# A change to a kernel

A Trainium2 kernel in Tile for eight cores. Each change is traced through the code before it is run; then its result is given, and at the end why.

## The inputs

From the reference program:

~~~python
kernel_name = 'mk_adj_resnorm_d1_adj_r2_e8f7cf'
~~~

The reference program's inputs, by name, type and shape, before any split over the cores:

~~~text
x: bfloat16 [32, 256, 384]
adj: bfloat16 [32, 256, 256]
L0_gnn_wq: bfloat16 [384, 384]
L0_gnn_bq: bfloat16 [384]
L0_gnn_wk: bfloat16 [384, 384]
L0_gnn_bk: bfloat16 [384]
L0_gnn_wv: bfloat16 [384, 384]
L0_gnn_bv: bfloat16 [384]
L0_gnn_wo: bfloat16 [384, 384]
L0_gnn_bo: bfloat16 [384]
L0_gnn_w1: bfloat16 [384, 1536]
L0_gnn_b1: bfloat16 [1536]
L0_gnn_w2: bfloat16 [1536, 384]
L0_gnn_b2: bfloat16 [384]
L0_gnn_alpha1: bfloat16 [384]
L0_gnn_gamma1: bfloat16 [384]
L0_gnn_alpha2: bfloat16 [384]
L0_gnn_gamma2: bfloat16 [384]
~~~

## The kernel

This version passes the check below.

~~~python
from concourse import mybir
from concourse.libnrt import PhysicalAddress, get_fabric, logical_to_physical_core_id
BF = mybir.dt.bfloat16
F32 = mybir.dt.float32
ACT = mybir.ActivationFunctionType
ALU = mybir.AluOpType
NB, T, D, H, DH, F = 4, 256, 384, 8, 48, 1536
TOK = NB * T
SCALE = DH ** -0.5
ORDERED = {mybir.EngineType.PE, mybir.EngineType.Activation, mybir.EngineType.DVE, mybir.EngineType.Pool}
OUT_WEIGHT = 1500
PRIORITY = ()
SUM_MIN, SUM_MAX, ADJ_MAX = 1e-12, 1e30, 40.0
class Op:
    pass
class Schedule:
    def __init__(self):
        self.ops, self.spec, self.tiles, self.arrival, self.order = [], {}, {}, {}, []
    def op(self, eng, dur, fn, reads, writes, uses=(), table=None, boost=0):
        o = Op()
        o.eng, o.dur, o.fn, o.reads, o.writes, o.table, o.boost = eng, dur, fn, list(reads), list(writes), table, boost
        o.temps = [k for k in dict.fromkeys([*reads, *writes, *uses])]
        self.ops.append(o)
    def prepare(self):
        ops = self.ops
        writers, users = {}, {}
        for i, o in enumerate(ops):
            o.i = i
            o.temps = [k for k in o.temps if k in self.spec]
            for k in o.temps:
                users.setdefault(k, []).append(i)
            for k in o.writes:
                writers.setdefault(k, []).append(i)
        for o in ops:
            o.pre = {w for k in o.reads for w in writers.get(k, ()) if w != o.i}
            o.ready0 = max([self.arrival.get(k, 0) for k in o.reads] + [0])
        phases = sorted({o.table for o in ops if o.table is not None})
        for a, b in zip(phases, phases[1:]):
            last = {o.i for o in ops if o.table == a}
            feed = {j for i in last for j in ops[i].pre if ops[j].eng == "PE"}
            for o in ops:
                if o.table == b:
                    o.pre |= last
                    for j in list(o.pre):
                        if ops[j].eng == "PE":
                            ops[j].pre |= feed
        self.post = [[] for _ in ops]
        for o in ops:
            for p in o.pre:
                self.post[p].append(o.i)
        rank = [None] * len(ops)
        def longest(i):
            if rank[i] is None:
                rank[i] = ops[i].dur + 100 + ops[i].boost + max([longest(j) for j in self.post[i]] + [0])
            return rank[i]
        for i in range(len(ops)):
            longest(i)
        self.users, self.phases = users, phases
        return rank
    def place(self, rank):
        ops, users, post = self.ops, self.users, self.post
        free = {o.eng: 0 for o in ops}
        end = [None] * len(ops)
        ready = [o.ready0 for o in ops]
        held, left, rings = {}, {k: len(u) for k, u in users.items()}, {}
        waiting = [len(o.pre) for o in ops]
        avail = {i for i in range(len(ops)) if not waiting[i]}
        loaded = self.phases[0]
        self.order = []
        while avail:
            best = {}
            for i in avail:
                o = ops[i]
                t = max(free[o.eng], ready[i])
                need = {}
                for k in o.temps:
                    if k not in held:
                        tag, bufs = self.spec[k][3:5]
                        ring = rings.setdefault(tag, [])
                        j = len(ring) + need.get(tag, 0) - bufs
                        need[tag] = need.get(tag, 0) + 1
                        if j >= 0:
                            if j >= len(ring) or ring[j][0] is None:
                                t = None
                                break
                            t = max(t, ring[j][0] + 110)
                if t is None:
                    continue
                if o.table not in (None, loaded):
                    t += 1300
                best.setdefault(o.eng, []).append((t, -rank[i], i))
            if not best:
                return None
            choice = None
            for l in best.values():
                t0 = min(l)[0]
                r, t, i = min((r, t, i) for t, r, i in l if t <= t0 + 60)
                if choice is None or t < choice[0]:
                    choice = t, i
            t, i = choice
            o = ops[i]
            if o.table is not None:
                loaded = o.table
            for k in o.temps:
                if k not in held:
                    held[k] = [None]
                    rings[self.spec[k][3]].append(held[k])
            o.start = t
            end[i] = free[o.eng] = t + o.dur
            for k in o.temps:
                left[k] -= 1
                if not left[k]:
                    held[k][0] = max(end[u] for u in users[k])
            self.order.append(i)
            avail.discard(i)
            for j in post[i]:
                lag = 200 if o.eng == "PE" and ops[j].eng != "PE" else 120
                ready[j] = max(ready[j], end[i] + lag)
                waiting[j] -= 1
                if not waiting[j]:
                    avail.add(j)
        return max(end)
    def in_order(self):
        for o in self.ops:
            o.temps = [k for k in o.temps if k in self.spec]
        self.order = list(range(len(self.ops)))
    def position(self, key):
        return next(n for n, i in enumerate(self.order) if key in self.ops[i].writes)
    def emit(self, a, b):
        for i in self.order[a:b]:
            o = self.ops[i]
            for k in o.temps:
                if k not in self.tiles:
                    pool, shape, dt, tag, bufs = self.spec[k]
                    self.tiles[k] = pool.tile(shape, dt, name="t_" + k.replace(".", "_"), tag=tag, bufs=bufs)
            o.fn()
def input_shard_spec():
    c = ("core_a", "core_b", "hbm")
    return {"x": (c, None, None), "adj": (c, None, None)}
def kernel(tc, ins, outs):
    nc = tc.nc
    out = outs[0]
    g = {k[7:]: v for k, v in ins.items() if k.startswith("L0_gnn_")}
    x, adj = ins["x"], ins["adj"]
    xf = x[:, :, :].rearrange("b t d -> (b t) d")
    with (
        tc.sbuf_pool(name="const", bufs=1) as cp,
        tc.sbuf_pool(name="work", bufs=2) as wp,
        tc.psum_pool(name="psA", bufs=2) as psA,
        tc.psum_pool(name="psB", bufs=2) as psB,
        tc.psum_pool(name="psT", bufs=2) as psT,
    ):
        xt = cp.tile([128, 8, D], BF, name="xt")
        wqk = wp.tile([128, 2, 3, D], BF, name="wqk", tag="pT")
        wq, wk = wqk[:, 0], wqk[:, 1]
        wv = cp.tile([128, 3, D], BF, name="wv")
        wo = cp.tile([128, 3, D], BF, name="wo")
        w1 = cp.tile([128, 3, F], BF, name="w1")
        w2 = cp.tile([128, 12, D], BF, name="w2")
        ad = cp.tile([128, NB, 2, T], BF, name="ad")
        R = cp.tile([8, 128], BF, name="R")
        R2 = cp.tile([18, 128], BF, name="R2")
        warm = cp.tile([128, 512], BF, name="warm")
        eps = cp.tile([128, 2], F32, name="eps")
        ident = cp.tile([128, 128], BF, name="ident")
        ones = cp.tile([128, 128], BF, name="ones")
        wqp = cp.tile([128, 3, H, 64], BF, name="wqp")
        wkp = cp.tile([128, 3, H, 64], BF, name="wkp")
        va = cp.tile([128, 8, H, 50], BF, name="va")
        mhalf = cp.tile([128, 2], F32, name="mhalf")
        kw = {k: g[k][:, :].rearrange("(c p) f -> p c f", p=128) for k in ("wq", "wk", "wv", "wo", "w1", "w2")}
        xk = xf.rearrange("(n p) d -> p n d", p=128)
        nc.vector.memset(warm[:], 0.0)
        nc.vector.memset(R[:], 0.0)
        nc.gpsimd.memset(ones[:], 1.0)
        for i, (v_, e_) in enumerate((("bq", nc.sync), ("bk", nc.scalar))):
            e_.dma_start(out=R[4 * i:4 * i + 4, :].rearrange("q (j e) -> q j e", j=2)[:, :, 0:DH],
                         in_=g[v_][:].rearrange("(q j d) -> q j d", q=4, j=2))
        nc.sync.dma_start(out=xt[:, 0:4], in_=xk[:, 0:4])
        nc.scalar.dma_start(out=wq, in_=kw["wq"])
        nc.sync.dma_start(out=wk, in_=kw["wk"])
        nc.gpsimd.affine_select(out=ident[:], in_=ones[:], compare_op=ALU.is_equal, fill=0.0,
                                base=0, pattern=[[-1, 128]], channel_multiplier=1)
        for (v_, a, n) in (("bv", 8, 3), ("gamma1", 11, 3), ("b1", 14, 12)):
            nc.gpsimd.dma_start(out=R2[a - 8:a - 8 + n, :], in_=g[v_][:].rearrange("(n p) -> n p", p=128))
        nc.sync.dma_start(out=wv[:], in_=kw["wv"])
        nc.sync.dma_start(out=ad[:, 0:2], in_=adj[0:2, :, :].rearrange("b (n p) k -> p b n k", p=128))
        nc.sync.dma_start(out=xt[:, 4:8], in_=xk[:, 4:8])
        nc.sync.dma_start(out=ad[:, 2:4], in_=adj[2:4, :, :].rearrange("b (n p) k -> p b n k", p=128))
        nc.sync.dma_start(out=wo[:], in_=kw["wo"])
        rows = {}
        def load_row(v_):
            t_ = cp.tile([128, D], BF, name="r_" + v_)
            nc.sync.dma_start(out=t_[:], in_=g[v_][:].unsqueeze(0).broadcast_to([128, D]))
            rows[v_] = t_
        for v_ in ("bo", "alpha1", "gamma1", "b2"):
            load_row(v_)
        nc.sync.dma_start(out=w1[:], in_=kw["w1"])
        for v_ in ("alpha2", "gamma2"):
            load_row(v_)
        nc.sync.dma_start(out=w2[:], in_=kw["w2"])
        nc.vector.memset(wqp[:, :, :, DH:64], 0.0)
        nc.vector.memset(wkp[:, :, :, DH:64], 0.0)
        nc.vector.memset(va[:, :, :, DH:DH + 1], 1.0)
        nc.vector.memset(mhalf[:], -0.5)
        nc.vector.memset(eps[:, 0:1], 1e-6)
        nc.vector.memset(eps[:, 1:2], 1e-5)
        cols = cp.tile([128, 8], F32, name="cols")
        cols2 = cp.tile([128, 18], F32, name="cols2")
        bqs = cp.tile([128, 4], F32, name="bqs")
        bvb = cp.tile([128, 3, 128], BF, name="bvb")
        qT = [cp.tile([128, 4, 512], BF, name=f"qT{i}") for i in range(2)]
        kT = [cp.tile([128, 4, 512], BF, name=f"kT{i}") for i in range(2)]
        ea = [cp.tile([128, 2, T], BF, name=f"ea{b}") for b in range(NB)]
        recips = cp.tile([128, 8, H], F32, name="recips")
        xT = [cp.tile([128, 3, 512], BF, name=f"xT{i}") for i in range(2)]
        x1T = [cp.tile([128, 3, 512], BF, name=f"x1T{i}") for i in range(2)]
        xb = [cp.tile([128, D], BF, name=f"xb{i}") for i in range(8)]
        x1b = xb
        xg = [cp.tile([128, D], BF, name=f"xg{i}") for i in range(8)]
        every = cp.tile([128, 56, D], BF, name="every")
        mine = cp.tile([128, 8, D], BF, name="mine")
        junk = cp.tile([128, 1], F32, name="junk")
        bad = cp.tile([128, 1], F32, name="bad")
        bads = cp.tile([128, 8, 1], F32, name="bads")
        badi = cp.tile([128, 1], mybir.dt.int32, name="badi")
        rbo = cp.tile([128, D], BF, name="rbo")
        PE, AC, DV, PO = "PE", "ACT", "DVE", "POOL"
        sch = Schedule()
        cur = [sch]
        class Tiles:
            def __getitem__(self, k):
                return cur[0].tiles[k]
        tl = Tiles()
        def op(*a_, **k_):
            cur[0].op(*a_, **k_)
        def temp(key, pool, shape, dt, tag, bufs):
            cur[0].spec[key] = (pool, shape, dt, tag, bufs)
        for k, t in dict(x0=3200, wq=4050, wk=5000, R=5200, wv=5900, ad0=6700, x1=7900, ad1=8700, wo=9600, R2=9700,
                         bo=9900, alpha1=10200, gamma1=10500, b2=10800, w1=14400, alpha2=14700, gamma2=15000,
                         w2=18600).items():
            sch.arrival[k] = t
        def matmuls(lst):
            for dst, l, r, st, sp in lst:
                nc.tensor.matmul(dst, l, r, start=st, stop=sp)
        def warm_up(k):
            temp("warm", psA, [128, 2, 512], F32, "s", 2)
            op(PE, 3000, lambda: matmuls([(tl["warm"][:, i % 2, :], warm[:, 0:128], warm[:], True, True)
                                          for i in range(k)]), (), ["warm"], boost=1e9)
        def setup():
            op(DV, 369, lambda: nc.vector.tensor_copy(wqp[:, :, :, 0:DH], wq.rearrange("p c (h e) -> p c h e", h=H)),
               ["wq"], ["wqp"])
            op(DV, 369, lambda: nc.vector.tensor_copy(wkp[:, :, :, 0:DH], wk.rearrange("p c (h e) -> p c h e", h=H)),
               ["wk"], ["wkp"])
            temp("c1", psT, [128, 8], BF, "tp", 2)
            op(PE, 30, lambda: nc.tensor.transpose(tl["c1"][:], R[:], ident[0:8, 0:8]), ["R"], ["c1"])
            def f():
                nc.vector.tensor_copy(cols[:], tl["c1"][:])
                nc.vector.tensor_scalar(bqs[:], cols[:, 0:4], SCALE, None, ALU.mult)
            op(DV, 200, f, ["c1"], ["cols"])
            temp("c2", psT, [128, 18], BF, "tp", 2)
            op(PE, 30, lambda: nc.tensor.transpose(tl["c2"][:], R2[:], ident[0:18, 0:18]), ["R2"], ["c2"])
            def f2():
                nc.vector.tensor_copy(cols2[:], tl["c2"][:])
                nc.vector.tensor_copy(bvb[:], tl["c2"][:, 0:3].unsqueeze(2).broadcast_to([128, 3, 128]))
            op(DV, 600, f2, ["c2"], ["cols2"])
            temp("rc", psB, [128, D], F32, "mm", 2)
            op(PE, 592, lambda: matmuls([(tl["rc"][:], bvb[:, c, :], wo[:, c, :], c == 0, c == 2) for c in range(3)]),
               ["cols2", "wo"], ["rc"])
            op(DV, 469, lambda: nc.vector.tensor_tensor(rbo[:], tl["rc"][:], rows["bo"][:], ALU.add), ["rc", "bo"], ["rbo"])
        def residual(n):
            op(PO, 864, lambda: nc.gpsimd.tensor_tensor(xb[n][:], xt[:, n], rbo[:], ALU.add), [f"x{n // 4}", "rbo"], [f"xb{n}"])
        def x_transpose(n):
            t = f"xt{n}"
            temp(t, psT, [128, 3, 128], BF, "tp", 2)
            def f():
                for c in range(3):
                    nc.tensor.transpose(tl[t][:, c, :], xt[:, n, c * 128:(c + 1) * 128], ident[:])
            op(PE, 230, f, [f"x{n // 4}"], [t])
            dst = xT[n // 4][:, :, (n % 4) * 128:(n % 4 + 1) * 128]
            if n % 2:
                op(AC, 371, lambda: nc.scalar.copy(dst, tl[t][:]), [t], [f"xT{n}"])
            else:
                op(DV, 265, lambda: nc.vector.tensor_copy(dst, tl[t][:]), [t], [f"xT{n}"])
            residual(n)
            op(PO, 864, lambda: nc.gpsimd.tensor_tensor(xg[n][:], xt[:, n], rows["gamma2"][:], ALU.add),
               [f"x{n // 4}", "gamma2"], [f"xg{n}"])
        def adj_transpose(b):
            t = f"at{b}"
            temp(t, psT, [128, 2, 2, 128], BF, "tp", 2)
            def f():
                for kt in range(2):
                    for qt in range(2):
                        nc.tensor.transpose(tl[t][:, kt, qt, :], ad[:, b, qt, kt * 128:(kt + 1) * 128], ident[:])
            op(PE, 256, f, [f"ad{b // 2}"], [t])
            op(AC, 478, lambda: nc.scalar.activation(ea[b][:], tl[t][:].rearrange("p k n t -> p k (n t)"), ACT.Exp),
               [t], [f"ea{b}"], table=0)
        def qk(hf, pr):
            t = f"qk{hf}{pr}"
            temp(t, psA, [128, 2, 512], F32, "s", 2)
            for i, (w_, k) in enumerate(((wqp, "wqp"), (wkp, "wkp"))):
                op(PE, 790, lambda i=i, w_=w_: matmuls([
                    (tl[t][:, i, :], w_[:, c, 2 * pr:2 * pr + 2, :].rearrange("p h e -> p (h e)"), xT[hf][:, c, :],
                     c == 0, c == 2) for c in range(3)]), [f"xT{n}" for n in range(4 * hf, 4 * hf + 4)] + [k], [t, f"{t}.{i}"])
            op(AC, 571, lambda: nc.scalar.activation(qT[hf][:, pr], tl[t][:, 0, :], ACT.Identity, bias=bqs[:, pr:pr + 1],
                                                     scale=SCALE), [f"{t}.0", "cols"], [f"qT{hf}{pr}"], uses=[t])
            op(DV, 658, lambda: nc.vector.tensor_scalar(kT[hf][:, pr], tl[t][:, 1, :], cols[:, 4 + pr:5 + pr], None,
                                                        ALU.add), [f"{t}.1", "cols"], [f"kT{hf}{pr}"], uses=[t])
        def vproj(n):
            t = f"v{n}"
            temp(t, psB, [128, D], F32, "mm", 2)
            op(PE, 592, lambda: matmuls([(tl[t][:], xT[n // 4][:, c, (n % 4) * 128:(n % 4 + 1) * 128], wv[:, c, :],
                                          c == 0, c == 2) for c in range(3)]), [f"xT{n}", "wv"], [t])
            op(AC, 400, lambda: nc.scalar.copy(va[:, n, :, 0:DH], tl[t][:].rearrange("p (h e) -> p h e", h=H)),
               [t], [f"va{n}"])
        def scores(b, pr):
            t, e, p = f"s{b}{pr}", f"e{b}{pr}", f"pT{b}"
            o = b % 2 * T
            temp(t, psA, [128, 2, 512], F32, "s", 2)
            temp(e, wp, [128, 2, 512], BF, "e_", 2)
            temp(p, wp, [128, H, 2, T], BF, "pT", 2)
            q_, k_ = qT[b // 2], kT[b // 2]
            op(PE, 380, lambda: matmuls([
                (tl[t][:, j, kt * 256:(kt + 1) * 256], k_[64 * j:64 * j + 64, pr, o + kt * 128:o + kt * 128 + 128],
                 q_[64 * j:64 * j + 64, pr, o:o + T], True, True) for kt in range(2) for j in range(2)]),
               [f"qT{b // 2}{pr}", f"kT{b // 2}{pr}"], [t])
            op(AC, 904, lambda: nc.scalar.activation(tl[e][:], tl[t][:], ACT.Exp), [t], [e], table=(0, 0, 2, 4)[b])
            op(DV, 602, lambda: nc.vector.tensor_tensor(
                tl[p][:, 2 * pr:2 * pr + 2].rearrange("p j k t -> p j (k t)"), tl[e][:],
                ea[b][:].rearrange("p k t -> p (k t)").unsqueeze(1).broadcast_to([128, 2, 512]), ALU.mult),
               [e, f"ea{b}"], [p])
        def rstd(src, key, out, scale, e, act):
            temp("v" + out, wp, [128, 1], F32, "rv", 4)
            temp(out, wp, [128, 1], F32, "rr", 4)
            v_ = "v" + out
            if act:
                op(AC, 188, lambda: nc.scalar.activation(tl[v_][:], src(), ACT.Sqrt, bias=eps[:, e:e + 1], scale=scale),
                   [key], [v_], table=6)
                op(DV, 75, lambda: nc.vector.reciprocal(tl[out][:], tl[v_][:]), [v_], [out])
            else:
                def f():
                    nc.gpsimd.tensor_scalar(tl[v_][:], src(), scale, (1e-6, 1e-5)[e], ALU.mult, ALU.add)
                    nc.gpsimd.tensor_tensor(tl[out][:], tl[v_][:], mhalf[:, 0:1], ALU.pow)
                op(PO, 700, f, [key], [out], uses=[v_])
        def square_sum(y, q, w):
            temp("q" + w, wp, [128, D], BF, "sq", 2)
            temp(w, wp, [128, 1], F32, "ssq", 4)
            op(AC, 506, lambda: nc.scalar.activation(tl["q" + w][:], tl[y][:], ACT.Square, accum_out=tl[w][:]),
               [y], ["q" + w, w])
        def attend(n):
            b, qt = n // 2, n % 2
            p, pc, c_, ct, tp1, tp2, po, y, xn = (f"{k}{n}" for k in
                                                  ("pT", "pc", "ctx", "ctxT", "tpa", "tpb", "po", "y", "xn"))
            p = f"pT{b}"
            temp(pc, psB, [128, H, 49], F32, "mm", 2)
            temp(c_, wp, [128, H, DH], BF, "ctx", 3)
            op(PE, 560, lambda: matmuls([
                (tl[pc][:, h, :], tl[p][:, h, kt, qt * 128:(qt + 1) * 128], va[:, 2 * b + kt, h, 0:49], kt == 0, kt == 1)
                for h in range(H) for kt in range(2)]), [p, f"va{2 * b}", f"va{2 * b + 1}"], [pc])
            def f():
                rs = recips[:, n, :]
                nc.vector.reciprocal(rs, tl[pc][:, :, 48])
                nc.vector.tensor_tensor(tl[c_][:], tl[pc][:, :, 0:DH], rs.unsqueeze(2).broadcast_to([128, H, DH]), ALU.mult)
            op(DV, 750, f, [pc], [c_, f"rec{n}"])
            temp(tp1, psT, [128, 3, 128], BF, "tp", 2)
            temp(ct, wp, [128, 3, 128], BF, "ctxT", 3)
            def f2():
                c2 = tl[c_][:].rearrange("p h e -> p (h e)")
                for c in range(3):
                    nc.tensor.transpose(tl[tp1][:, c, :], c2[:, c * 128:(c + 1) * 128], ident[:])
            op(PE, 230, f2, [c_], [tp1])
            op(AC, 371, lambda: nc.scalar.copy(tl[ct][:], tl[tp1][:]), [tp1], [ct])
            temp(po, psB, [128, D], F32, "mm", 2)
            temp(y, wp, [128, D], BF, "y", 3)
            op(PE, 592, lambda: matmuls([(tl[po][:], tl[ct][:, c, :], wo[:, c, :], c == 0, c == 2) for c in range(3)]),
               [ct, "wo"], [po])
            op(DV, 469, lambda: nc.vector.tensor_tensor(tl[y][:], tl[po][:], xb[n][:], ALU.add), [po, f"xb{n}"], [y])
            square_sum(y, None, f"ssa{n}")
            rstd(lambda: tl[f"ssa{n}"][:], f"ssa{n}", f"ra{n}", 1.0 / D, 0, False)
            temp(xn, wp, [128, D], BF, "xn", 3)
            op(DV, 529, lambda: nc.vector.scalar_tensor_tensor(tl[xn][:], tl[y][:], tl[f"ra{n}"][:], rows["alpha1"][:],
                                                               ALU.mult, ALU.mult), [y, f"ra{n}", "alpha1"], [xn])
            x1 = f"x1_{n}"
            temp(x1, wp, [128, D], BF, "x1", 3)
            op(DV, 269, lambda: nc.vector.tensor_tensor(tl[x1][:], tl[xn][:], rows["gamma1"][:], ALU.add),
               [xn, "gamma1"], [x1])
            op(PO, 864, lambda: nc.gpsimd.tensor_tensor(x1b[n][:], tl[x1][:], rows["b2"][:], ALU.add), [x1, "b2"], [f"x1b{n}"])
            temp(tp2, psT, [128, 3, 128], BF, "tp", 2)
            def f3():
                for c in range(3):
                    nc.tensor.transpose(tl[tp2][:, c, :], tl[x1][:, c * 128:(c + 1) * 128], ident[:])
            op(PE, 230, f3, [x1], [tp2])
            op(AC, 371, lambda: nc.scalar.copy(x1T[n // 4][:, :, (n % 4) * 128:(n % 4 + 1) * 128], tl[tp2][:]),
               [tp2], [f"x1T{n}"])
        GROUPS = ((0, 1), (2, 3), (4, 5), (6, 7))
        def ff1(gr):
            w = 128 * len(GROUPS[gr])
            k = 1024 // w
            h = f"hT{gr}"
            temp(h, wp, [128, 12, w], BF, "hT", 2)
            src = x1T[gr // 2][:, :, gr % 2 * 256:(gr % 2 + 1) * 256]
            u = 512 // w
            def part(t, m0):
                for m in range(m0, m0 + u):
                    matmuls([(tl[t][:, m % k, :], w1[:, c, m * 128:(m + 1) * 128], src[:, c], c == 0, c == 2)
                             for c in range(3)])
            for m0 in range(0, 12, u):
                t = f"f{gr}_{m0 // k}"
                if m0 % k == 0:
                    temp(t, psA, [128, k, w], F32, "s", 2)
                op(PE, 790, lambda t=t, m0=m0: part(t, m0),
                   [f"x1T{n}" for n in GROUPS[gr]] + ["w1"], [f"{t}.{m0}"], uses=[t])
                for m in range(m0, m0 + u):
                    op(AC, 571 if w == 512 else 358, lambda m=m, t=t: nc.scalar.activation(
                        tl[h][:, m, :], tl[t][:, m % k, :], ACT.Silu, bias=cols2[:, 6 + m:7 + m]),
                       [f"{t}.{m0}", "cols2"], [h, f"{h}.{m}"], uses=[t], table=(1, 3, 5, 5)[gr])
        def ff2(n):
            gr, i = n // 2, n % 2
            h, pz, y2, v1, v, st, mv = f"hT{gr}", f"pz{n}", f"y2{n}", f"va2_{n}", f"vv{n}", f"st{n}", f"mv{n}"
            temp(pz, psB, [128, D], F32, "mm", 2)
            op(PE, 2370, lambda: matmuls([(tl[pz][:], tl[h][:, m, i * 128:(i + 1) * 128], w2[:, m, :], m == 0, m == 11)
                                          for m in range(12)]), [h, "w2"], [pz])
            for k, tag in ((y2, "y2"), (v1, "v1"), (v, "v")):
                temp(k, wp, [128, D], BF, tag, 2)
            act = n > 5
            op(DV, 469, lambda: nc.vector.tensor_tensor(tl[y2][:], tl[pz][:], x1b[n][:], ALU.add),
               [pz, f"x1b{n}"], [y2])
            square_sum(y2, None, f"ssb{n}")
            rstd(lambda: tl[f"ssb{n}"][:], f"ssb{n}", f"rb{n}", 1.0 / D, 0, act)
            op(DV, 269, lambda: nc.vector.tensor_tensor(tl[v1][:], tl[y2][:], rows["alpha2"][:], ALU.mult), [y2, "alpha2"], [v1])
            op(DV, 529, lambda: nc.vector.scalar_tensor_tensor(tl[v][:], tl[v1][:], tl[f"rb{n}"][:], xg[n][:], ALU.mult, ALU.add),
               [v1, f"rb{n}", f"xg{n}"], [v])
            temp(st, wp, [128, 6], F32, "st", 2)
            temp(mv, wp, [128, 2], F32, "mv", 3)
            def f():
                nc.vector.bn_stats(tl[st][:], tl[v][:])
                nc.vector.bn_aggr(tl[mv][:], tl[st][:])
            op(DV, 670, f, [v], [mv], uses=[st])
            rstd(lambda: tl[mv][:, 1:2], mv, f"rl{n}", 1.0, 1, act)
            op(DV, 290, lambda: nc.vector.tensor_scalar(mine[:, n, :], tl[v][:], tl[mv][:, 0:1], tl[f"rl{n}"][:],
                                                        ALU.subtract, ALU.mult), [v, mv, f"rl{n}"], [f"mine{n}"],
               boost=OUT_WEIGHT * (8 - n))
        def check():
            temp("okr", wp, [128, 8 * H], F32, "okr", 1)
            temp("oks", wp, [128, 1], F32, "oks", 1)
            temp("okb", wp, [128, 2], BF, "okb", 1)
            temp("okm", psB, [128, 2], F32, "mm", 2)
            temp("amax", wp, [128, NB], F32, "amax", 1)
            temp("okq", wp, [128, 8 * H], F32, "okq", 1)
            temp("oka", wp, [128, NB], F32, "oka", 1)
            for b in range(NB):
                op(DV, 560, lambda b=b: nc.vector.tensor_reduce(
                    tl["amax"][:, b:b + 1], ad[:, b].rearrange("p n k -> p (n k)"), mybir.AxisListType.X, ALU.max,
                    apply_absolute_value=True), [f"ad{b // 2}"], ["amax"])
            def f():
                r = recips[:].rearrange("p n h -> p (n h)")
                nc.vector.tensor_scalar(tl["okr"][:], r, SUM_MAX ** -1, None, ALU.is_ge)
                nc.vector.scalar_tensor_tensor(tl["okq"][:], r, SUM_MIN ** -1, tl["okr"][:], ALU.is_le, ALU.mult)
                nc.vector.tensor_reduce(tl["oks"][:], tl["okq"][:], mybir.AxisListType.X, ALU.min)
                nc.vector.tensor_scalar(tl["oka"][:], tl["amax"][:], ADJ_MAX, None, ALU.is_le)
                nc.vector.tensor_copy(tl["okb"][:, 0:1], tl["oks"][:])
                nc.vector.tensor_reduce(tl["okb"][:, 1:2], tl["oka"][:], mybir.AxisListType.X, ALU.min)
            op(DV, 900, f, ["amax"] + [f"rec{n}" for n in range(8)], ["okb"], uses=["okr", "okq", "oks", "oka"])
            op(PE, 60, lambda: matmuls([(tl["okm"][:], ones[:], tl["okb"][:], True, True)]), ["okb"], ["okm"])
            def f2():
                nc.vector.tensor_reduce(bad[:], tl["okm"][:], mybir.AxisListType.X, ALU.add)
                nc.vector.tensor_scalar(bad[:], bad[:], 255.5, None, ALU.is_lt)
            op(DV, 300, f2, ["okm"], ["bad"])
        def safe_scores(b):
            p = f"pT{b}"
            temp(p, wp, [128, H, 2, T], BF, "pT", 2)
            o = b % 2 * T
            q_, k_ = qT[b // 2], kT[b // 2]
            for qt in range(2):
                for pr in range(4):
                    u = f"{b}{qt}{pr}"
                    temp("s" + u, psA, [128, 2, 512], F32, "s", 2)
                    temp("l" + u, wp, [128, 2, T], F32, "y2", 2)
                    temp("m" + u, wp, [128, 2], F32, "ssq", 4)
                    temp("e" + u, wp, [128, 2, T], BF, "e_", 2)
                    temp("t" + u, psT, [128, 2, 2, 128], BF, "tp", 2)
                    def f(u=u, qt=qt, pr=pr):
                        for j in range(2):
                            nc.tensor.matmul(tl["s" + u][:, j, 0:T], q_[64 * j:64 * j + 64, pr, o + qt * 128:o + qt * 128 + 128],
                                             k_[64 * j:64 * j + 64, pr, o:o + T], start=True, stop=True)
                    op(PE, 300, f, [], ["s" + u])
                    def f(u=u, qt=qt):
                        l, m = tl["l" + u], tl["m" + u]
                        nc.vector.tensor_tensor(l[:], tl["s" + u][:, :, 0:T],
                                                ad[:, b, qt].unsqueeze(1).broadcast_to([128, 2, T]), ALU.add)
                        nc.vector.tensor_reduce(m[:], l[:], mybir.AxisListType.X, ALU.max)
                        nc.vector.tensor_tensor(l[:], l[:], m[:].unsqueeze(2).broadcast_to([128, 2, T]), ALU.subtract)
                    op(DV, 1600, f, ["s" + u], ["l" + u], uses=["m" + u])
                    op(AC, 600, lambda u=u: nc.scalar.activation(tl["e" + u][:], tl["l" + u][:], ACT.Exp),
                       ["l" + u], ["e" + u], table=0)
                    def f(u=u):
                        for j in range(2):
                            for kt in range(2):
                                nc.tensor.transpose(tl["t" + u][:, j, kt, :], tl["e" + u][:, j, kt * 128:(kt + 1) * 128],
                                                    ident[:])
                    op(PE, 300, f, ["e" + u], ["t" + u])
                    op(DV, 500, lambda u=u, qt=qt, pr=pr: nc.vector.tensor_copy(
                        tl[p][:, 2 * pr:2 * pr + 2, :, qt * 128:(qt + 1) * 128], tl["t" + u][:]), ["t" + u], [p])
        warm_up(7)
        setup()
        for n in range(8):
            x_transpose(n)
        for b in range(NB):
            adj_transpose(b)
        for hf in range(2):
            for pr in range(4):
                qk(hf, pr)
        for n in range(8):
            vproj(n)
        for b in range(NB):
            for pr in range(4):
                scores(b, pr)
        for n in range(8):
            attend(n)
        for gr in range(4):
            ff1(gr)
        for n in range(8):
            ff2(n)
        op(AC, 188, lambda: nc.scalar.activation(junk[:], eps[:, 0:1], ACT.Sqrt), [], ["junk"], table=6, boost=20000)
        check()
        rank = sch.prepare()
        if PRIORITY:
            rank = [-PRIORITY.index(i) for i in range(len(rank))]
        sch.place(rank)
        ov = out[:, :, :].rearrange("(r b) (t p) d -> r p (b t) d", b=NB, p=128)
        fabric = get_fabric()
        pieces = ((0, 2), (2, 4), (4, 5), (5, 6), (6, 7), (7, 8))
        def exchange(cc, pieces, which, first_use, own, eng, etype):
            for gi in which:
                lo, hi = pieces[gi]
                own.dma_start(out=ov[0, :, lo:hi], in_=mine[:, lo:hi, :])
            for arm in tc.SwitchCoreId(list({mybir.EngineType.Pool, etype})):
                rank = arm.logical % 8
                first = arm.logical - rank
                def address(r):
                    return PhysicalAddress.from_phys(logical_to_physical_core_id(first + r, arm.node_id_4),
                                                     node_id=arm.node_id_4)
                def mask(r):
                    me, to = address(r), address(0)
                    return fabric.reachable_engines(me.rid, int(me.se_id), to.rid, int(to.se_id))
                for gi in which:
                    lo, hi = pieces[gi]
                    w = hi - lo
                    slot = lambda a, b: every[:, lo * 7 + (a - 1) * w:lo * 7 + (b - 1) * w, :]
                    last = hi == 8 and len(cc.sems) > len(pieces)
                    parts = ((1, 5, gi), (5, 8, len(pieces))) if last else ((1, 8, gi),)
                    if rank:
                        to = address(0)
                        (si,) = [s_ for a, b, s_ in parts if a <= rank < b]
                        cc.remote_dma(slot(rank, rank + 1), mine[:, lo:hi, :], remote_sem=cc.sems[si], pid=to.pnc,
                                      routing_id=to.rid, dma_engine_mask=mask(rank))
                        continue
                    if first_use and gi == which[0]:
                        cc.wait_entry_barrier(synchronizes=[every[:]])
                    for a, b, s_ in parts:
                        cc.wait_inc(cc.sems[s_], sum(bin(mask(r)).count("1") for r in range(a, b)), acquire=[slot(a, b)])
                        got = slot(a, b).rearrange("p (r t) d -> p r t d", t=w)
                        for t in range(w):
                            eng.dma_start(out=ov[a:b, :, lo + t].rearrange("r p d -> p r d"), in_=got[:, :, t])
        groups = (([0], "mine1"), ([1], "mine3"), ([2, 3], "mine5"), ([4, 5], "mine7"))
        chip = [list(range(8))]
        with tc.collective(replica_groups=chip, shared_outs=[every[:], bads[:]], sems=len(pieces) + 2) as cc:
            done = 0
            for which, key in groups:
                end = sch.position(key) + 1
                with tc.manual_schedule(engines=ORDERED):
                    sch.emit(done, end)
                done = end
                if which == groups[-1][0]:
                    cc.remote_dma_broadcast_einops(bads[:], bad[:], remote_sem=cc.sems[len(pieces) + 1],
                                                   repeat="R p f -> S p R f")
                exchange(cc, pieces, which, which == [0], nc.scalar if which[0] == 4 else nc.sync, nc.sync, mybir.EngineType.SP)
            cc.wait_inc(cc.sems[len(pieces) + 1], 16, acquire=[bads[:]])
        nc.vector.tensor_reduce(badi[:], bads[:].rearrange("p r f -> p (r f)"), mybir.AxisListType.X, ALU.max)
        flag = nc.values_load(badi[0:1, 0:1], engines=(mybir.EngineType.PE, mybir.EngineType.Activation, mybir.EngineType.DVE,
                                                      mybir.EngineType.Pool), min_val=0, max_val=1)
        with tc.If(flag > 0, preferred_fallthrough_block=False):
            slow = cur[0] = Schedule()
            for n in range(8):
                residual(n)
            for b in range(NB):
                safe_scores(b)
                attend(2 * b)
                attend(2 * b + 1)
            for gr in range(4):
                ff1(gr)
                ff2(2 * gr)
                ff2(2 * gr + 1)
            slow.in_order()
            slow.emit(0, len(slow.order))
            whole = ((0, 8),)
            with tc.collective(replica_groups=chip, shared_outs=[every[:]], sems=1) as cc:
                exchange(cc, whole, [0], True, nc.gpsimd, nc.gpsimd, mybir.EngineType.Pool)
~~~

## The check

Each version is built for the chip and then run in the instruction-level simulator with its race detector on. The run must end, and the outputs must be finite and agree with the reference within bounds. A version can fail by a data race, a semaphore race, a deadlock, NaN or inf, wrong values, a read of memory that it has not written, or a refusal by the build. The simulator fills memory that was never written with NaN and refuses most reads of bytes that still belong to an earlier tile. Tile gives a tile its slot at its first write; tiles of one tag take their slots in the order in which the code first writes them, while other ready work may be reordered; a deadlock over slots is found when the kernel is built. The race detector takes semaphore waits and drains, with what follows from them, as order. Queue order serves between TensorE's matmuls and transposes, except in the row-tile case below; on another engine it does not order a compute instruction's write after an earlier compute instruction's read, whatever the distance. It also counts as data races, when nothing orders them, two engines on one PSUM bank and 32-partition quadrant, reads included; two matmuls from different row tiles of one tiling mode into one bank and quadrant; and two Pool instructions in which different Q7 cores both read or both write the same 16 partitions, the cores being counted from each operand's start partition. A wait on an engine's compute instruction covers its earlier compute instructions. Most reads of SBUF or PSUM bytes last written under another tensor's name are refused, padding included.

## Change 1, to the kernel above

~~~diff
--- before.py
+++ after.py
@@ -9,7 +9,25 @@
 SCALE = DH ** -0.5
 ORDERED = {mybir.EngineType.PE, mybir.EngineType.Activation, mybir.EngineType.DVE, mybir.EngineType.Pool}
 OUT_WEIGHT = 1500
-PRIORITY = ()
+PRIORITY = (
+    0, 104, 145, 162, 16, 309, 230, 81, 14, 68, 138, 254, 128, 272, 108, 233, 376, 159, 158, 29, 98, 334, 267, 10,
+    152, 260, 222, 82, 283, 134, 51, 343, 202, 36, 127, 292, 110, 259, 314, 252, 45, 73, 178, 31, 135, 105, 249, 84,
+    377, 188, 362, 52, 55, 242, 56, 17, 185, 302, 100, 236, 231, 169, 286, 11, 137, 340, 303, 103, 255, 19, 312,
+    349, 287, 209, 325, 54, 251, 316, 275, 245, 168, 86, 211, 50, 396, 58, 64, 307, 300, 323, 253, 41, 146, 360,
+    166, 139, 333, 70, 67, 117, 69, 106, 6, 21, 282, 212, 383, 171, 191, 328, 123, 246, 77, 363, 3, 57, 27, 174,
+    358, 53, 218, 113, 281, 129, 390, 353, 83, 132, 224, 62, 118, 37, 223, 148, 121, 154, 140, 164, 111, 61, 114,
+    332, 228, 229, 78, 339, 165, 198, 404, 296, 153, 262, 270, 359, 49, 208, 155, 367, 327, 248, 276, 221, 201, 347,
+    38, 186, 99, 95, 124, 97, 80, 378, 72, 150, 308, 318, 42, 133, 25, 144, 147, 216, 355, 393, 39, 329, 205, 115,
+    356, 250, 160, 5, 192, 47, 335, 183, 107, 263, 274, 71, 241, 9, 35, 170, 210, 375, 196, 141, 74, 22, 206, 380,
+    277, 87, 199, 8, 278, 311, 109, 89, 379, 112, 142, 15, 321, 66, 65, 214, 30, 261, 94, 23, 149, 194, 395, 258,
+    40, 43, 172, 389, 273, 7, 369, 256, 372, 371, 18, 48, 175, 204, 93, 195, 285, 102, 313, 220, 76, 180, 85, 130,
+    279, 90, 176, 217, 344, 213, 28, 388, 92, 136, 338, 298, 288, 322, 34, 271, 187, 373, 364, 197, 63, 350, 402,
+    119, 239, 370, 12, 59, 126, 190, 317, 264, 184, 200, 244, 238, 227, 386, 207, 391, 125, 336, 284, 257, 398, 232,
+    167, 101, 75, 163, 320, 234, 225, 290, 304, 240, 354, 96, 60, 203, 13, 2, 131, 88, 297, 319, 348, 397, 189, 247,
+    91, 143, 345, 44, 226, 157, 243, 26, 79, 361, 365, 394, 315, 294, 299, 46, 289, 392, 352, 20, 368, 4, 151, 384,
+    173, 179, 331, 293, 120, 1, 310, 219, 381, 326, 182, 235, 301, 366, 268, 399, 400, 156, 33, 330, 181, 32, 403,
+    291, 280, 295, 161, 237, 177, 266, 401, 324, 337, 357, 342, 385, 122, 193, 269, 374, 265, 351, 387, 341, 215,
+    305, 346, 306, 24, 116, 382)
 SUM_MIN, SUM_MAX, ADJ_MAX = 1e-12, 1e30, 40.0
 class Op:
     pass
@@ -324,7 +342,7 @@
                 (tl[t][:, j, kt * 256:(kt + 1) * 256], k_[64 * j:64 * j + 64, pr, o + kt * 128:o + kt * 128 + 128],
                  q_[64 * j:64 * j + 64, pr, o:o + T], True, True) for kt in range(2) for j in range(2)]),
                [f"qT{b // 2}{pr}", f"kT{b // 2}{pr}"], [t])
-            op(AC, 904, lambda: nc.scalar.activation(tl[e][:], tl[t][:], ACT.Exp), [t], [e], table=(0, 0, 2, 4)[b])
+            op(AC, 904, lambda: nc.scalar.activation(tl[e][:], tl[t][:], ACT.Exp), [t], [e], table=(0, 0, 0, 2)[b])
             op(DV, 602, lambda: nc.vector.tensor_tensor(
                 tl[p][:, 2 * pr:2 * pr + 2].rearrange("p j k t -> p j (k t)"), tl[e][:],
                 ea[b][:].rearrange("p k t -> p (k t)").unsqueeze(1).broadcast_to([128, 2, 512]), ALU.mult),
@@ -413,7 +431,7 @@
                 for m in range(m0, m0 + u):
                     op(AC, 571 if w == 512 else 358, lambda m=m, t=t: nc.scalar.activation(
                         tl[h][:, m, :], tl[t][:, m % k, :], ACT.Silu, bias=cols2[:, 6 + m:7 + m]),
-                       [f"{t}.{m0}", "cols2"], [h, f"{h}.{m}"], uses=[t], table=(1, 3, 5, 5)[gr])
+                       [f"{t}.{m0}", "cols2"], [h, f"{h}.{m}"], uses=[t], table=(1, 3, 3, 3)[gr])
         def ff2(n):
             gr, i = n // 2, n % 2
             h, pz, y2, v1, v, st, mv = f"hT{gr}", f"pz{n}", f"y2{n}", f"va2_{n}", f"vv{n}", f"st{n}", f"mv{n}"
@@ -562,16 +580,16 @@
                         got = slot(a, b).rearrange("p (r t) d -> p r t d", t=w)
                         for t in range(w):
                             eng.dma_start(out=ov[a:b, :, lo + t].rearrange("r p d -> p r d"), in_=got[:, :, t])
-        groups = (([0], "mine1"), ([1], "mine3"), ([2, 3], "mine5"), ([4, 5], "mine7"))
+        groups = ([0], [1], [2, 3], [4, 5])
         chip = [list(range(8))]
         with tc.collective(replica_groups=chip, shared_outs=[every[:], bads[:]], sems=len(pieces) + 2) as cc:
             done = 0
-            for which, key in groups:
-                end = sch.position(key) + 1
+            for which in groups:
+                end = 1 + max(sch.position(f"mine{n}") for n in range(pieces[which[-1]][1]))
                 with tc.manual_schedule(engines=ORDERED):
                     sch.emit(done, end)
                 done = end
-                if which == groups[-1][0]:
+                if which == groups[-1]:
                     cc.remote_dma_broadcast_einops(bads[:], bad[:], remote_sem=cc.sems[len(pieces) + 1],
                                                    repeat="R p f -> S p R f")
                 exchange(cc, pieces, which, which == [0], nc.scalar if which[0] == 4 else nc.sync, nc.sync, mybir.EngineType.SP)
~~~

### Trace

**Step 1, the hunks in order.**
- `PRIORITY` goes from `()` to a long tuple of op numbers. It replaces the `rank` passed to `sch.place`, and so alters the emission order over the tags "s", "mm", "tp", "pT", "hT" and the small work tags.
- `scores`: the table numbers become `(0, 0, 0, 2)[b]`, which alters the edges that `prepare` adds.
- `ff1`: the table numbers become `(1, 3, 3, 3)[gr]`, with the same kind of effect.
- `groups` loses its key strings, and `end` becomes one plus the maximum position over all `mine` rows below the piece's upper bound. The last-group test becomes `which == groups[-1]`.
- No shape, tag, semaphore count or instruction operand changes.

**Step 2, does the tuple cover every op?** `rank = [-PRIORITY.index(i) for i in range(len(rank))]` raises if an index is missing, so the ops are counted.
- `warm_up` is 1 (op 0) and `setup` is 8 (1 to 8).
- `x_transpose` has 4 each: 32 (9 to 40).
- `adj_transpose` is 8 (41 to 48), `qk` is 8 × 4 = 32 (49 to 80), `vproj` is 16 (81 to 96), `scores` is 48 (97 to 144).
- `attend` has 13 per row: 104 (145 to 248).
- `ff1`: w = 256, k = 4, u = 2, so 6 PE and 12 ACT ops, 18 per group: 72 (249 to 320).
- `ff2` has 9 ops for n ≤ 5 and 11 for n = 6, 7: 54 + 22 = 76 (321 to 396).
- `junk` is 397 and `check` has 7 ops (398 to 404).

The total is 405, with a top index of 404. The tuple's largest entry is 404, and 0, 397 and 403 are present. The range matches exactly; each member was not ticked off singly.

**Step 3, can the new table numbers make a cycle?** The sorted phases are 0, 1, 2, 3, 6.
- Phase 0 holds the four adjacency exps and scores 0 to 2. Phase 1 is `ff1(0)`, phase 2 is scores 3, phase 3 is `ff1(1..3)`, phase 6 is the Sqrt ops.
- `o.pre |= last` makes `ff1(0)` wait for scores 2. Scores 2 needs qT1 and kT1, which need only inputs. No attend op carries a table.
- Scores 3 waits for the Silu of group 0, which needs x1T0 and x1T1, from `attend(0)` and `attend(1)` over pT0.
- Groups 1 to 3 wait for scores 3, and nothing in scores 3 needs them.
- The `feed` edges make the PE ops of one phase follow the PE ops feeding the previous phase, in the same direction.

The edges are acyclic.

**Step 4, does pT with two slots fit phase 0?** pT2 is the third allocation: j = 2 + 0 − 2 = 0, so `ring[0]`, pT0, must be released. Its users are scores 0 and attend 0 and 1, whose `pc` matmuls need va0, va1 and a "mm" slot only. They do not need `ff1`, so scores 2 can proceed before phase 1. pT3 needs pT1 gone, which attend 2 and 3 provide. The tile `wqk` shares the tag but is not in the model; its readers are ops 1 and 2, and every `qk` reads "wqp" or "wkp", so both precede the first write of pT0. That slot question ends here.

**Step 5, can an arbitrary rank break an order that matters?** `place` picks only from `avail`, whose members have all of `pre` placed, so every keyed read follows its writers. The unkeyed hazards are few.
- `x1b = xb`: the write to `x1b[n]` needs x1, which needs xn and y, and y is what read `xb[n]`.
- `bqs` is written in the op keyed "cols", and `bvb` in the op keyed "cols2".
- `recips` is read by the check through `rec{n}`.
- `ident`, `eps`, `mhalf` and the va ones column are written before any emission.

Any complete topological order therefore traces the right data, and Tile supplies the semaphores, as the slots and accesses are still tiles.

**Step 6, does emission in this order hold on slots?** A tile is allocated only if `ring[j][0]` is not None, which is set after all users of that earlier tile are placed. In the emitted order every user of a reused slot's old tile thus precedes the new tile's first write. With engines in that order, each wait points to an earlier instruction, so a completed `place` cannot give a slot cycle.

**Step 7, can `place` itself get stuck?** It returns None when no candidate has a start, and the caller ignores that; `position` would then raise StopIteration.
- The suspect is "s" (2 slots) against "hT" (2 slots), because groups 1 to 3 now share phase 3. If both "s" slots held group 3 tiles while hT1 and hT2 were unfinished, hT3 would find `ring[1]` unreleased.
- Group 3's PE ops are 303, 306, 309, 312, 315, 318. Op 309 stands sixth in the tuple, and 312 and 303 are early too, so the preference is real once x1T6 and x1T7 exist.
- Those follow scores 3 through all of attend 6 and 7: 560 + 750 + 230 + 371 + 592 + 469 + 506 + 700 + 529 + 269 + 230 + 371, about 5.6 µs plus lags near 2 µs.
- Groups 1 and 2 have 24 Silu of 358, about 8.6 µs of ACT work, and their PE ops run ahead of it. Group 1 has 267 early as well, and `t <= t0 + 60` lets the tuple decide only among near-equal start times.

The window is thus narrow but not excluded on paper. A tuple spanning exactly this version's 405 ops, next to matching changes of phases, fits an order obtained from this same deterministic `place`. The jam is not shown by the printed lines.

**Step 8, group boundaries.** Group `[0]` has upper bound 2, so `end` covers mine0 and mine1 in whichever order; `[1]` covers 0 to 3; `[2, 3]` covers 0 to 5; `[4, 5]` covers 0 to 7. Each set contains the previous one, so `end` never drops below `done`, and `emit(done, end)` at worst is empty. `sch.emit` precedes `exchange`, so each `mine[:, lo:hi]` has been written before its DMA. `which == groups[-1]` is true only for `[4, 5]`, and the scalar queue choice still uses `which[0] == 4`.

**Step 9, is `bad` emitted before it is broadcast?** Ops beyond the last `mine` are never emitted, so 404 must come earlier. It follows 402 (needs rec7), then 403 (a "mm" slot, 60 ns, priority almost last). rec7 is made at the second op of attend 7, while mine7 still needs the rest of attend, group 3's 12 Silu, a 2370 matmul and the norms. When a "mm" slot is free and pz6 or pz7 is not ready, 403 has the earlier t, and priority counts only within 60 ns. That leaves several microseconds, so 404 lands ahead.

**Step 10, PSUM rules under reordering.** The Trainium skill says TensorE writes from different row tiles into one bank collide. In `scores`, j = 0 and 1 write `tl[t][:, j]`, one 2 KiB bank each, and a new tile waits for the old one's readers. Groups in `ff1` share a bank by two m values, each a closed start/stop chain, so no open group is cleared.

**Step 11, weighing.** Once `bad` is emitted before its broadcast, values and synchronisation do not depend on the order chosen. The remaining risks are a stuck `place` and a missing index, neither shown. The riskiest access is `bad` in the broadcast, closed by the slack before mine7. The forecast is a pass.

Verdict before the run: it passes the check (chance of passing: 87 in 100).

### Result

The version passed the check.

## Why change 1 passed

A near version read memory that it had not written, or went out of bounds:

~~~text
concourse.bass_interp.WorkerFailure: Worker process crashed during simulation: 1 (exit code 1), 2 (exit code 1), 3 (exit code 1), 4 (exit code 1), 5 (exit code 1), 6 (exit code 1), 7 (exit code 1), 8 (exit code 1)
Worker 1 raised RuntimeError: Attempt to read data for sbuf tensor mine_197 (id: 63) accessed memory that's uninitialized
(The other workers' errors are in this exception's `raised`, and on stderr.)
~~~

From that version to this one:

~~~diff
--- before.py
+++ after.py
@@ -581,14 +581,14 @@
                         for t in range(w):
                             eng.dma_start(out=ov[a:b, :, lo + t].rearrange("r p d -> p r d"), in_=got[:, :, t])
-        groups = (([0], "mine1"), ([1], "mine3"), ([2, 3], "mine5"), ([4, 5], "mine7"))
+        groups = ([0], [1], [2, 3], [4, 5])
         chip = [list(range(8))]
         with tc.collective(replica_groups=chip, shared_outs=[every[:], bads[:]], sems=len(pieces) + 2) as cc:
             done = 0
-            for which, key in groups:
-                end = sch.position(key) + 1
+            for which in groups:
+                end = 1 + max(sch.position(f"mine{n}") for n in range(pieces[which[-1]][1]))
                 with tc.manual_schedule(engines=ORDERED):
                     sch.emit(done, end)
                 done = end
-                if which == groups[-1][0]:
+                if which == groups[-1]:
                     cc.remote_dma_broadcast_einops(bads[:], bad[:], remote_sem=cc.sems[len(pieces) + 1],
                                                    repeat="R p f -> S p R f")
~~~

It could most easily break where each exchange copies rows of `mine` to `out`: the DMA reads `mine[:, lo:hi, :]`, and Tile orders it only after writes already emitted.

The near version ended emission at one named row, `end = sch.position(key) + 1`, with keys `"mine1"`, `"mine3"`, `"mine5"`, `"mine7"`. That suffices only if no lower row is placed later. The tuple in `PRIORITY` does not promise that: by the op count `mine6` is 385 and `mine7` is 396, and 396 stands far earlier in the tuple than 385. With `mine7` first, `sch.emit(done, end)` leaves out op 385, and nothing emits it later, since this is the last group. The exchange then reads a never-written row, which matches "sbuf tensor mine_197 ... uninitialized". The message does not name the row, so the pair 6 and 7 is likely only.

Here `end = 1 + max(sch.position(f"mine{n}") for n in range(pieces[which[-1]][1]))` takes the latest of rows 0–1, 0–3, 0–5 and 0–7, so every row read has been emitted. In the earlier passing kernel the boost `OUT_WEIGHT * (8 - n)` favoured rows in ascending order. The rule comes from the code and the message.

On a chip. No chip run of this version is shown, and a pass in the simulator leaves that open.

The trace in hindsight. The forecast was right. Step 8 decided it: the bound covers the rows "in whichever order", and emission precedes the reads. It does not say that the replaced key line would fail, and step 11 names `bad` rather than `mine` as the riskiest access.

No conclusion of a step is shown false, but step 4 takes pT0, pT1, pT2 as the allocation order, which the code does not fix: scores 0 to 2 share phase 0 and the tuple ranks them. Its argument carries over to any order of the three, since the attend ops that release them carry no table. Recounted: 405 ops; 5577 ns for one row's chain; 24 × 358 = 8592 ns.

Step 2 left the tuple's members unticked, and steps 7 and 9 rested on timing estimates and on a guess about the tuple's origin. The pass settles for this order that no index is missing, that `place` does not jam before the last `mine` row, and that `bad` is emitted before its broadcast.

To carry over. When a scheduler's priorities change, check every cut in the emitted order that names one op as the last: it must lie at or after the maximum position over all rows the following DMA reads.
